# A change to a kernel

A Trainium2 kernel in raw Bass. Each change is traced through the code before it is run; then its result is given, and at the end why.

## The inputs

From the reference program:

~~~python
kernel_name = 'mk_xattn_ffn_d4_seqx_r4_d018c2'
~~~

The reference program's inputs, by name, type and shape:

~~~text
x: float32 [8, 256, 256]
ctx_1024: float32 [8, 256, 256]
mask_BxS2_bk0: bool [8, 256]
mask_Bx1xSxS2_bf0: bool [8, 1, 256, 256]
L0_xattn_Wk: float32 [256, 256]
L0_xattn_Wq: float32 [256, 256]
L0_xattn_Wv: float32 [256, 256]
L0_xattn_Wo: float32 [256, 256]
L0_ffn_gate_w: float32 [256, 8]
L0_ffn_w1: float32 [8, 256, 1024]
L0_ffn_b1: float32 [8, 1024]
L0_ffn_w2: float32 [8, 1024, 256]
L0_ffn_b2: float32 [8, 256]
L1_xattn_ln_x_w: float32 [256]
L1_xattn_ln_x_b: float32 [256]
L1_xattn_ln_l_w: float32 [256]
L1_xattn_ln_l_b: float32 [256]
L1_xattn_Wq: float32 [256, 512]
L1_xattn_Wkv: float32 [256, 1024]
L1_xattn_q_scale: float32 [64]
L1_xattn_k_scale: float32 [64]
L1_xattn_Wo: float32 [512, 256]
L1_xattn_ln_o_w: float32 [256]
L1_xattn_ln_o_b: float32 [256]
L1_ffn_W_in: float32 [256, 1024]
L1_ffn_b_in: float32 [1024]
L1_ffn_W_out: float32 [1024, 256]
L1_ffn_b_out: float32 [256]
L2_xattn_ln_media_w: float32 [256]
L2_xattn_ln_media_b: float32 [256]
L2_xattn_ln_lat_w: float32 [256]
L2_xattn_ln_lat_b: float32 [256]
L2_xattn_Wq: float32 [256, 512]
L2_xattn_Wk: float32 [256, 512]
L2_xattn_Wv: float32 [256, 512]
L2_xattn_Wout: float32 [512, 256]
L2_ffn_Wg: float32 [256, 8]
L2_ffn_bg: float32 [8]
L2_ffn_W1: float32 [8, 256, 512]
L2_ffn_b1: float32 [8, 512]
L2_ffn_W2: float32 [8, 512, 256]
L2_ffn_b2: float32 [8, 256]
L3_xattn_wq_w: float32 [256, 256]
L3_xattn_wq_b: float32 [256]
L3_xattn_wk_w: float32 [256, 256]
L3_xattn_wk_b: float32 [256]
L3_xattn_wv_w: float32 [256, 256]
L3_xattn_wv_b: float32 [256]
L3_xattn_wo_w: float32 [256, 256]
L3_xattn_wo_b: float32 [256]
L3_xattn_ln_g: float32 [256]
L3_xattn_ln_b: float32 [256]
L3_ffn_w1: float32 [1024, 256]
L3_ffn_b1: float32 [1024]
L3_ffn_w2: float32 [256, 1024]
L3_ffn_b2: float32 [256]
~~~

## The kernel

This version passes the check below. Parts that the changes do not touch are left out, as marked.

~~~python
import numpy as np
import concourse.bass as bass
import concourse.mybir as mybir
from contextlib import ExitStack
ACT = mybir.ActivationFunctionType
ALU = mybir.AluOpType
AX = mybir.AxisListType
F32 = mybir.dt.float32
F32R = mybir.dt.float32r
BF16 = mybir.dt.bfloat16
U8 = mybir.dt.uint8
I32 = mybir.dt.int32
MAGIC = 12582912.0
BIG = float(2.0 ** 123)
COLS = {}
ROWS = {}
def _lay_cols():
    o = 0
    for name, n in (("lxw", 2), ("lxb", 2), ("llw", 2), ("llb", 2), ("ks", 1), ("qs", 1),
                    ("mw", 2), ("mb", 2), ("zw", 2), ("zb", 2), ("bin", 8), ("bq", 2), ("even", 1), ("odd", 1)):
        COLS[name] = (o, n)
        o += n
    return o
def _lay_rows():
    o = 0
    for name, n in (("low", 256), ("lob", 256), ("bout", 256), ("bk", 256), ("bv", 256), ("bo", 256),
                    ("lng", 256), ("lnb", 256), ("fb1", 1024), ("fb2", 256), ("bg", 8)):
        ROWS[name] = (o, n)
        o += n
    return o
NCOL = _lay_cols()
NROW = _lay_rows()
class Flag:
    def __init__(self, sem, step=1, base=0):
        self.sem, self.step, self.base = sem, step, base
    def after(self, n):
        return Flag(self.sem, self.step, self.base + n * self.step)
class Seat:
    def __init__(self, e, sem):
        self.e, self.sem, self.n, self.met = e, sem, 0, {}
    def wait_ge(self, flag, n):
        value = flag.base + n * flag.step
        if n > 0 and self.met.get(id(flag.sem), 0) < value:
            self.e.wait_ge(flag.sem, value)
            self.met[id(flag.sem)] = value
    def mark(self, ins):
        ins.then_inc(self.sem, 1)
        self.n += 1
        return self.n
    def settle(self, n=None):
        n = self.n if n is None else n
        if self.met.get(id(self.sem), 0) < n:
            self.e.wait_ge(self.sem, n)
            self.met[id(self.sem)] = n
    def chain(self, ins):
        self.mark(ins)
        self.settle()
class Turns:
    def __init__(self, banks, takers):
        self.banks, self.takers = banks, takers
        self.at = {k: i for i, k in enumerate(takers)}
    def bank(self, k):
        return self.banks[self.at[k] % len(self.banks)]
    def before(self, k):
        i = self.at[k] - len(self.banks)
        return self.takers[i] if i >= 0 else None
def region(base, own=F32):
    state = [0]
    def take(words, dt=own, **dims):
        v = base[:, state[0]:state[0] + words]
        state[0] += words
        assert state[0] <= base.shape[1], (state[0], base.shape)
        if dt is not own:
            v = v.bitcast(dt)
        if dims:
            names = list(dims)
            v = v.rearrange("p (" + " ".join(names) + ") -> p " + " ".join(names),
                            **{k: dims[k] for k in names[1:]})
        return v
    return take
def tiles(v):
    return [v[:, i, :] for i in range(v.shape[1])]
def wview(dram):
    return dram.rearrange("(k p) n -> p k n", p=128)
class Core:
    def __init__(self, nc, io, out, ctx):
# ... lines 87 to 115 left out
        self.banks = [ctx.enter_context(nc.psum_tensor(f"bank{i}", [128, 512], F32)) for i in range(8)]
        self.ids = sb("ids", [128, 2, 16], I32)
        self.gates = sb("gates", [128, 2, 16])
        self.scratch = {n: nc.dram_tensor(n, shape, F32, kind="Internal").ap()
                        for n, shape in (("sorted_h0", (23 * 128, 258)), ("sorted_h2", (39 * 128, 258)),
                                         ("given_y0", (2048 + 23 * 128, 256)), ("given_y2", (4096 + 39 * 128, 256)))}
    def sb(self, name, shape, dt=F32):
        return self.ctx.enter_context(self.nc.sbuf_tensor(name, shape, dt))
    def arena(self, name, words, dt=F32):
        if self.scope is None:
            self.scope = ExitStack()
        return self.scope.enter_context(self.nc.sbuf_tensor(name, [128, words], dt))
    def leave(self):
        self.scope.close()
        self.scope = None
    def flag(self, name, events=0, step=1):
        if name not in self.flags:
            self.flags[name] = Flag(self.ctx.enter_context(self.nc.semaphore(name)), step)
            self.used[name] = 0
        f = self.flags[name].after(self.used[name])
        self.used[name] += events
        return f
    def dma(self, name, events=1):
        return self.flag("d_" + name, events, 16)
    def col(self, name, j=0):
        o, _ = COLS[name]
        return self.cols[:, o + j:o + j + 1]
    def row(self, name):
        o, n = ROWS[name]
        return self.rows[:, o:o + n]
    def bank(self, i):
        return self.banks[i][:, :]
    def stats(self, v, dst, src, t, flag=None):
        v.chain(v.e.bn_stats(self.st[:, t % 8, :], src))
        ins = v.e.bn_aggr(dst, self.st[:, t % 8, :])
        if flag is not None:
            ins.then_inc(flag.sem, 1)
    def rstd(self, g, dst, var, n, flag, eps=1e-5, op=ALU.add):
        g.chain(g.e.tensor_scalar(dst, var, eps, None, op))
        g.e.tensor_tensor(dst, dst, self.nhalf[:, 0:n], ALU.pow).then_inc(flag.sem, 1)
    def residual(self, v, t, src, heir, flag=None):
        if flag is None:
            v.chain(v.e.tensor_tensor(self.X[:, t, :], src, self.X[:, t, :], ALU.add))
        else:
            v.e.tensor_tensor(self.X[:, t, :], src, self.X[:, t, :], ALU.add).then_inc(flag[0].sem, 1)
            v.wait_ge(*flag)
        if heir:
            self.stats(v, self.mv[:, t, :], self.X[:, t, :], t, self.stat_of[heir] if t % 4 == 3 else None)
class Fence:
    def __init__(self, k, own=("pe", "dv", "ac", "po")):
        self.flags = {n: k.flag("fence_" + n, 1) for n in own}
    def raise_(self, seat, name):
        seat.e.drain().then_inc(self.flags[name].sem, 1)
    def meet(self, seat, name):
        for n, f in self.flags.items():
            if n != name:
                seat.wait_ge(f, 1)
    def pass_(self, seat, name):
        self.raise_(seat, name)
        self.meet(seat, name)
class Norm:
    def __init__(self, k, tag, slots, affine=None, twice=False, fresh=False, hook=None):
        self.k, self.slots, self.affine, self.twice, self.fresh, self.hook = k, slots, affine, twice, fresh, hook
        self.source = None
        self.stat = k.flag("n_stat", 4)
        self.rsd = k.flag("n_rs", 4)
        self.tok = k.flag("n_tok", 4)
        self.tr = k.flag("n_tr", 8)
        self.ha = k.flag("n_ha", 4)
        self.hd = k.flag("n_hd", 4)
        k.stat_of[tag] = self.stat
    def keep(self, t):
        return self.slots[t % len(self.slots)]
    def order(self):
        for i in range(6):
            for what, g in (("stat", i), ("norm", i - 1), ("turn", i - 2)):
                if 0 <= g < 4:
                    yield what, g
    def pe(self, t, behind=None):
        k = self.k
        for g in range(4):
# ... lines 197 to 199 left out
            for c in range(2):
# ... lines 201 to 203 left out
                for j in range(4):
                    ins = t.e.transpose(b[:, j * 128:(j + 1) * 128], self.keep(4 * g + j)[:, c * 128:(c + 1) * 128], k.ident[:, :])
                ins.then_inc(self.tr.sem, 1)
            if behind and g:
                behind(g - 1)
        if behind:
            behind(3)
    def dv(self, v, amid=None):
        k = self.k
        for what, g in self.order():
            T = range(4 * g, 4 * g + 4)
            if what == "stat" and self.source:
                self.source(v, g)
            elif what == "stat" and self.fresh:
                v.wait_ge(k.setup.x[g], 1)
                for t in T:
# ... lines 220 to 225 left out
            elif what == "norm":
# ... lines 227 to 231 left out
                for t in T:
                    ins = v.e.tensor_scalar(self.keep(t), k.X[:, t, :], k.mv[:, t, 0:1], k.rs[:, t:t + 1], ALU.subtract, ALU.mult)
                ins.then_inc(self.tok.sem, 1)
                if amid and g == 0:
                    amid()
            elif what == "turn":
                if self.hook:
                    v.wait_ge(self.tok, g + 1)
                    for t in T:
                        self.hook(v, t, self.keep(t))
                v.wait_ge(self.tr, 2 * g + 2)
                o, i = k.HT[:, 1, g * 512:(g + 1) * 512], k.bank((2 * g + 1) % 4)
# ... lines 244 to 262 left out
    def po(self, g):
        k, eps = self.k, 1e-5
        for j in range(4):
            dst, var = k.rs[:, 4 * j:4 * j + 4], k.mv[:, 4 * j:4 * j + 4, 1]
            g.wait_ge(self.stat, j + 1)
            if self.twice:
                g.chain(g.e.tensor_scalar(dst, var, 1.0 + eps, eps * eps, ALU.mult, ALU.add))
            else:
                g.chain(g.e.tensor_scalar(dst, var, eps, None, ALU.add))
            g.e.tensor_tensor(dst, dst, k.nhalf[:, 0:4], ALU.pow).then_inc(self.rsd.sem, 1)
    def ready(self, seat, t):
        seat.wait_ge(self.ha, t // 4 + 1)
        seat.wait_ge(self.hd, t // 4 + 1)
class Setup:
    def __init__(self, k):
# ... lines 278 to 313 left out
    def po(self, g):
        g.wait_ge(self.made, 1)
    def factors(self, g):
        k = self.k
        g.wait_ge(self.cst_, 1)
        k.rstd(g, k.crs[:, :], k.cmv[:, :, 1], 16, self.crs)
    def dv(self, v):
        k = self.k
        v.e.memset(k.onesbb[:, :], 1.0)
        v.e.memset(k.onesf[:, :], 1.0)
        v.e.memset(k.nhalf[:, :], -0.5).then_inc(self.made.sem, 1)
    def group_dv(self, v, g):
        v.wait_ge(self.tr, 2 * g + 2)
        v.e.tensor_copy(self.k.ctxT[:, 1, g * 512:(g + 1) * 512], self.k.bank(4 + (2 * g + 1) % 4)).then_inc(self.cd.sem, 1)
# ... lines 328 to 344 left out
    def ac(self, a):
        c = self.k.io["ctx"].rearrange("(t p) d -> p t d", p=128)
        for g in range(4):
            a.e.dma_start(self.ctx0[:, 4 * g:4 * g + 4, :], c[:, 4 * g:4 * g + 4, :]).then_inc(self.ctx[g].sem, 16)
    def group_ac(self, a, g):
        a.wait_ge(self.tr, 2 * g + 1)
        a.e.activation(self.k.ctxT[:, 0, g * 512:(g + 1) * 512], self.k.bank(4 + (2 * g) % 4), ACT.Copy).then_inc(self.ca.sem, 1)
    def pe(self, t):
        t.wait_ge(self.idn, 1)
    def group_pe(self, t, g):
        k = self.k
        t.wait_ge(self.ctx[g], 1)
        for c in range(2):
            b = k.bank(4 + (2 * g + c) % 4)
            if g >= 2:
                t.wait_ge(self.ca if c == 0 else self.cd, g - 1)
            for j in range(4):
                ins = t.e.transpose(b[:, j * 128:(j + 1) * 128], self.ctx0[:, 4 * g + j, c * 128:(c + 1) * 128], k.ident[:, :])
            ins.then_inc(self.tr.sem, 1)
    def between(self, g):
        return (0, 1, 2) if g == 0 else (3,) if g == 1 else ()
class Layer0Attention:
    QUADS = 32
# ... lines 368 to 399 left out
    def step(self, n):
        b, q = divmod(n, 4)
        a, z = [], []
        if b < 7:
            a += {0: [("K", b + 1, 0)], 1: [("Q", b + 1, 0)], 3: [("V", b + 1, 0)]}.get(q, [])
        if q >= 2 and 1 <= b:
            z += [("ot", b - 1, 0), ("ot", b - 1, 1)] if q == 2 else [("on", b - 1, 0)]
        if q == 1 and b >= 2:
            z += [("out", b - 2, 0)]
        return a, z
    def free(self, t, key):
        was = self.T.before(key)
        if was is None:
            return
        kind, i, j = was
        if kind == "unit":
            q, x = divmod(i, 4)
# ... lines 417 to 432 left out
    def heads(self, n):
        b, q = divmod(n, 4)
        c, o = divmod(q, 2)
        return b, c, o, [8 * c + 2 * x + o for x in range(4)]
# ... lines 437 to 441 left out
        if kind in ("K", "Q"):
# ... lines 443 to 473 left out
    def pe(self, t):
# ... lines 475 to 481 left out
        for n, (mid, end) in enumerate(self.steps):
# ... lines 483 to 486 left out
            for x in range(4):
# ... lines 488 to 491 left out
                if 0 <= u < 4 * self.QUADS:
                    T = k.bank(self.T.bank(("unit", u, 0)))
# ... lines 494 to 516 left out
    def values(self, t, n):
# ... lines 518 to 523 left out
        O = self.k.bank(4)
# ... lines 525 to 528 left out
        ins.then_inc(self.pved.sem, 1)
    def turn_out(self, seat, u):
        seat.wait_ge(self.turned, u + 1)
        seat.wait_ge(self.pved, u // 4)
    def ac_piece(self, a, kind, b, j):
        k = self.k
# ... lines 535 to 549 left out
    def ac(self, a):
# ... lines 551 to 555 left out
        for n, (mid, end) in enumerate(self.steps):
# ... lines 557 to 573 left out
            for p in end:
                self.ac_piece(a, *p)
            if n >= 3 and n % 2:
                b, h = divmod((n - 3) // 2, 2)
                a.wait_ge(self.pved, n - 1)
# ... lines 579 to 639 left out
    def po(self, g):
        self.norm.po(g)
        self.k.setup.factors(g)
    def sp(self, s):
        pass
class Experts:
    SHIFTED, SELECTED, PLACED, KNOWN, GATED = 1, 2, 3, 4, 5
    def __init__(self, k, tag, heir, ff, topk, nt, temp, bias, nwb):
# ... lines 648 to 652 left out
        A = k.arena(tag + "a", 14880)
# ... lines 654 to 728 left out
    def biased(self, i):
        return i - 2 if 2 <= i < 18 else None
    def logits_pe(self, t, g):
        k, bk = self.k, self.k.bank(7)
        t.wait_ge(k.setup.gates, 2)
        self.norm.ready(t, 4 * g)
        for i in range(4 * g, 4 * g + 4):
            for c in range(2):
                ins = t.e.matmul(bk[:, i * 8:(i + 1) * 8], k.HT[:, c, i * 128:(i + 1) * 128], self.gw[:, c, :], start=c == 0, stop=c == 1)
        if g == 3:
            ins.then_inc(self.logits.sem, 1)
    def turn_pe(self, t, i):
        k, x = self.k, self.xs[i % 3]
        T = k.bank(6 + i % 2)
# ... lines 743 to 784 left out
    def over(self, x):
        return x.rearrange("p (t o) -> p t o", o=1).to_broadcast([128, 16, 8])
# ... lines 787 to 828 left out
    def route(self, v):
# ... lines 830 to 855 left out
        T = nb[cur]
# ... lines 857 to 904 left out
    def turn_dv(self, v, i):
        k = self.k
        v.wait_ge(self.xt_t, i + 1)
        v.wait_ge(self.up_q, (i - 1) * self.nq)
        for other in self.beside:
            other.block_dv(v, i, k.bank(6 + i % 2))
        if self.biased(i) is not None:
            v.e.tensor_copy(self.GT[i % 3][0:8, :], k.bank(6 + i % 2)[0:8, 256:384])
        v.e.tensor_copy(self.place[:, i:i + 1], self.xs[i % 3][:, 256:257].bitcast(I32))
        v.e.tensor_copy(self.xT[i % 2], k.bank(6 + i % 2)[:, 0:256].rearrange("p (k n) -> p k n", k=2)).then_inc(self.xt_d.sem, 1)
# ... lines 915 to 932 left out
    def load_w(self, s, i):
        w = self.w[i % self.nwb]
        s.wait_ge(self.routing, self.KNOWN)
        s.wait_ge(self.dn, i - self.nwb + 1)
        x = s.e.value_load(self.ex[0:1, i:i + 1], min_val=0, max_val=7)
        s.e.dma_start(w[:, 0:self.nw].rearrange("p (o n) -> p o n", o=1),
                      self.pack[bass.ds(x, 1), :, :].rearrange("o p n -> p o n")).then_inc(self.aw[i % self.nwb].sem, 16)
    def load_x(self, s, i):
        s.wait_ge(self.sc, self.n)
        s.wait_ge(self.xt_t, i - 2)
        s.wait_ge(self.xt_d, i - 2)
        s.e.dma_start(self.xs[i % 3], self.h[i * 128:(i + 1) * 128, :]).then_inc(self.ax[i % 3].sem, 16)
    def sp(self, s):
        self.fence.meet(s, "sp")
        s.e.dma_start(self.b2[0:8, :], self.b2d).then_inc(self.a_b2.sem, 16)
        for other in self.beside:
            other.ahead_sp(s)
        for i in range(self.nwb):
            self.load_w(s, i)
        for i in range(5):
            self.load_x(s, i)
        for i in range(self.nt):
            if i + 5 < self.nt:
                self.load_x(s, i + 5)
            if i + self.nwb < self.nt:
                self.load_w(s, i + self.nwb)
    def sp_finish(self, s):
        for i in range(3):
            s.wait_ge(self.ay[i], len(range(i, self.nt, 3)))
        for g in range(4):
            for c in range(self.topk):
                first = c * 2048 + g * 512
                s.e.dma_start(self.Y[c][:, 4 * g:4 * g + 4, :], self.y[first:first + 512, :].rearrange("(t p) n -> p t n", p=128)
                              ).then_inc(self.ag[self.topk * g + c].sem, 16)
class Perceiver:
    N = 128
    def __init__(self, k, which, heir, affine_x, affine_z):
        self.k, self.which, self.heir, self.affine_x = k, which, heir, affine_x
        wb = region(k.WB[:, 4096:8208])
        keep = wb(2048)
        r = region(k.arena(f"p{which}f", 14848))
        self.norm = Norm(k, f"p{which}", tiles(keep.rearrange("p (t d) -> p t d", t=8)), affine_z, twice=True)
        self.K, self.Q = [r(1024, c=2, n=512) for _ in range(2)], [r(512, c=2, n=256) for _ in range(2)]
        self.V = [r(1024, t=4, n=256) for _ in range(2)]
        self.P = [r(512) for _ in range(4)]
        self.mb, self.mk = [r(512) for _ in range(2)], r(512, dt=U8)
        self.xn = r(512, t=2, d=256)
        self.kn = [r(512) for _ in range(3)]
        self.PT = [[r(1024, k=4, n=256) for _ in range(2)] for _ in range(2)]
        self.xT = [wb(512, c=2, n=256) for _ in range(2)]
        self.OT = wb(1024, c=4, n=256)
        self.sm, self.rc, self.mx = k.small[:, 512:516], k.small[:, 516:520], k.small[:, 520:524]
        self.ss = [k.small[:, 528 + 8 * i:536 + 8 * i] for i in range(3)]
        self.qs8 = k.small[:, 524:525]
        if which == 1:
            self.a_mk = k.dma("mk", 1)
            self.masked = k.flag("p_masked", 8)
        self.ax = k.dma("px", 8)
        f = k.flag
        self.scored, self.maxed, self.exped, self.scaled = (f(n, 128) for n in ("scored", "maxed", "exped", "scaled"))
        self.turned, self.pt, self.recips, self.pved = f("turned", 128), f("pt", 128), f("recip", 128), f("pved", 32)
        self.oev = f("oev", 16)
        self.cxn, self.cxt, self.cxe = f("p_cxn", 8), f("p_cxt", 8), f("p_cxe", 8)
        self.mm, self.vmm, self.val = f("p_mm", 48), f("p_vmm", 32), f("p_val", 32)
        self.made = f("hi" if which == 1 else "lo", 48)
        self.opm, self.opx = f("outp", 8), f("res", 8)
        if which == 1:
            self.sq, self.ssd, self.rn, self.nrm, self.zt = (f(n, 48) for n in ("p_sq", "p_ss", "p_rn", "p_nrm", "ztr"))
            self.ost, self.orn, self.oy, self.oa = f("ost", 8), f("orn", 8), f("oy", 8), f("oa", 8)
            self.mzero = f("p_mzero", 1)
        self.fence = Fence(k)
        kq, out = ((0, 0.5, 1.5, 2.5, 3), (0, 0.5, 1, 2.5, 3, 4)) if which == 1 else ((0, 0.5), (0, 0.5, 1))
        steps = ((0, kq), (1, kq), (3, kq), (4, (0, 0.5)), (5, (0, 0.5)))
        self.agenda = {}
        for g in range(16):
            if g > 0 and g % 2 == 0:
                self.spread(8 * g + 6, out, "out", g // 2 - 1, 0)
            if g < 15:
                for j, (at, parts) in enumerate(steps):
                    self.spread(8 * g + at, parts, "make", g + 1, j)
            if g == 0 or g % 2 == 1 and g < 13:
                self.spread(8 * g + 6, (0, 0.5, 1), "context", 1 if g == 0 else g // 2 + 2, 0)
        self.early = [("context", 0, 0, s) for s in range(3)] + [("make", 0, j, s) for j, s in ((0, 0), (3, 0), (3, 1))]
        self.first = []
        for x in range(20):
            for j, (at, parts) in enumerate(steps):
                if x / 2 - at in parts and ("make", 0, j, parts.index(x / 2 - at)) not in self.early:
                    self.first.append(("make", 0, j, parts.index(x / 2 - at)))
        self.last = [("out", 7, 0, s) for s in range(len(out))]
        takes_m, takes_u, takes_n = [], [], []
        for i in range(-1, 2 * self.N + 9):
            for kind, g, j, s in (self.early + self.first if i < 0 else self.pieces(i / 2) if i < 2 * self.N + 8 else self.last):
                key = (kind, g, j)
                if s == (1 if kind == "context" else 0):
                    takes_m.append(key)
                if which == 1 and kind == "make" and j < 3:
                    if s == 1:
                        takes_n.append(key)
                    if s == 3:
                        takes_u.append(key)
                if which == 1 and kind == "out" and s == 3:
                    takes_n.append(key)
        self.M = Turns((6, 7) if which == 1 else (5, 6, 7), takes_m)
        self.U, self.Z = Turns((5,), takes_u), Turns((0, 1, 2), takes_n)
        k.leave()
    def spread(self, at, parts, *what):
        for s, part in enumerate(parts):
            self.agenda.setdefault(at + part, []).append((*what, s))
    def pieces(self, at):
        return self.agenda.get(at, ())
    def weights(self, W, ready):
        self.wq, self.wk, self.wv, self.wo = W
        self.ready_w = ready
    def of_unit(self, u):
        g, r = divmod(u, 8)
        return g, r // 4, r // 2 % 2, r % 2
    def free_m(self, t, key):
        was = self.M.before(key)
        if was is None:
            return
        kind, g, j = was
        if kind == "context":
            t.wait_ge(self.cxe, g + 1)
        elif kind == "out":
            t.wait_ge(self.opx if self.which == 2 else self.oy, g + 1)
        elif j >= 3:
            t.wait_ge(self.val, 2 * g + j - 2)
        else:
            t.wait_ge(self.nrm if self.which == 1 else self.made, 3 * g + j + 1)
    def free_z(self, seat, key):
        was = self.Z.before(key)
        if was is None:
            return
        kind, g, j = was
        if kind == "out":
            seat.wait_ge(self.opx, g + 1)
        else:
            seat.wait_ge(self.zt, 3 * g + j + 1)
    def rows_of(self, seat, b, j):
        k = self.k
        if j == 0:
            seat.wait_ge(self.cxe, b + 1)
            return self.xT[b % 2]
        self.norm.ready(seat, 2 * b)
        return k.HT[:, :, b * 256:b * 256 + 256]
    def pe_piece(self, t, kind, g, j, s):
        k, key = self.k, (kind, g, j)
        if kind == "context":
            if s == 1:
                bk = k.bank(self.M.bank(key))
                self.free_m(t, key)
                t.wait_ge(self.cxn, g + 1)
                for c in range(2):
                    for i in range(2):
                        ins = t.e.transpose(bk[:, (2 * c + i) * 128:(2 * c + i + 1) * 128], self.xn[:, i, c * 128:(c + 1) * 128], k.ident[:, :])
                ins.then_inc(self.cxt.sem, 1)
        elif kind == "out":
            if s < 2:
                bk = k.bank(self.M.bank(key))
                if s == 0:
                    self.free_m(t, key)
                    t.wait_ge(self.oev, 2 * g + 2)
                for c in range(4):
                    ins = t.e.matmul(bk[:, s * 256:(s + 1) * 256], self.OT[:, c, s * 128:(s + 1) * 128], self.wo[:, c, :],
                                     start=c == 0, stop=c == 3)
                if s == 1:
                    ins.then_inc(self.opm.sem, 1)
        elif s == 0:
            b, hg = divmod(g, 2)
            at = slice(hg * 256, hg * 256 + 256)
            bk = k.bank(self.M.bank(key))
            self.free_m(t, key)
            t.wait_ge(*self.ready_w)
            half = (0, 1, 1, 0, 1)[j]
            x = self.rows_of(t, b, half)
            w = (self.wk, self.wk, self.wq, self.wv, self.wv)[j]
            if j >= 3 or self.which == 1:
                for i in range(2):
                    for c in range(2):
# ... lines 1112 to 1118 left out
        elif s == 3:
            z, T, e = self.kn[self.Z.bank(key)], k.bank(5), 3 * g + j
            was = self.U.before(key)
            if was is not None:
                t.wait_ge(self.made, 3 * was[1] + was[2] + 1)
            t.wait_ge(self.nrm, e + 1)
            for c in range(2):
                for i in range(2):
                    ins = t.e.transpose(T[:, (2 * c + i) * 128:(2 * c + i + 1) * 128], z[:, i * 256 + c * 128:i * 256 + (c + 1) * 128], k.ident[:, :])
            ins.then_inc(self.zt.sem, 1)
    def pe(self, t):
        k = self.k
# ... lines 1131 to 1137 left out
        for i in range(0, self.N + 4, 2):
# ... lines 1139 to 1141 left out
            for x in range(2):
# ... lines 1143 to 1146 left out
                if 0 <= u < self.N:
                    T = k.bank(2 + u % 2)
# ... lines 1149 to 1152 left out
                    ins.then_inc(self.turned.sem, 1)
            if i % 4 == 2 and 0 <= i - 6 < self.N:
                self.values(t, (i - 6) // 4)
        for p in self.last:
            self.pe_piece(t, *p)
    def scores(self, t, i):
        k = self.k
        g, c, a, o = self.of_unit(i)
        rows = slice(64 * o, 64 * o + 64)
        t.wait_ge(self.made, 3 * g + 3)
        t.wait_ge(self.maxed if self.which == 1 else self.exped, i - 1)
        t.e.matmul(k.bank(i % 2), self.Q[g % 2][rows, c, a * 128:(a + 1) * 128], self.K[g % 2][rows, c, :],
                   start=True, stop=True).then_inc(self.scored.sem, 1)
    def values(self, t, n):
        k = self.k
        g, c = divmod(n, 2)
        t.wait_ge(self.oev, g)
        t.wait_ge(self.pt, 4 * n + 4)
        t.wait_ge(self.val, 2 * g + 2)
        for j in range(4):
            for o in range(2):
                h = 2 * c + o
                ins = t.e.matmul(k.bank(4)[64 * o:64 * o + 64, c * 256:c * 256 + 256], self.V[g % 2][:, j, h * 64:(h + 1) * 64],
                                 self.PT[n % 2][o][:, j, :], start=j == 0, stop=j == 3)
        ins.then_inc(self.pved.sem, 1)
    def ac_piece(self, a, kind, g, j, s):
        k, key = self.k, (kind, g, j)
        if kind == "context":
            if s == 2:
                w, bias = self.affine_x
# ... lines 1183 to 1190 left out
                ins.then_inc(self.cxe.sem, 1)
        elif kind == "make" and j >= 3:
            if s == 1:
                pair = j - 3
# ... lines 1195 to 1198 left out
        elif kind == "make" and self.which == 1:
            e = 3 * g + j
            if s == 1:
                self.free_z(a, key)
                a.wait_ge(self.mm, e + 1)
                a.e.activation(self.kn[self.Z.bank(key)], k.bank(self.M.bank(key)), ACT.Square).then_inc(self.sq.sem, 1)
            elif s == 4:
                a.wait_ge(self.zt, e + 1)
                a.wait_ge(self.scored, 8 * (g - 1))
                T = k.bank(5).rearrange("p (c n) -> p c n", c=2)
                dst, scale = (self.K[g % 2][:, :, j * 256:(j + 1) * 256], k.col("ks")) if j < 2 else (self.Q[g % 2], self.qs8)
                a.e.activation(dst, T, ACT.Copy, scale=scale).then_inc(self.made.sem, 1)
    def ac(self, a):
# ... lines 1212 to 1218 left out
        for i in range(0, self.N + 4, 2):
            for x in range(2):
                if i < self.N:
                    m = (i + x) % 4
                    P = self.P[m]
                    a.wait_ge(self.maxed, i + x + 1)
                    if self.which == 1:
                        ins = a.e.activation(P, P, ACT.Exp, scale=-1.0, bias=self.mx[:, m:m + 1], accum_out=self.sm[:, m:m + 1])
                    else:
# ... lines 1228 to 1230 left out
            for x in range(2):
# ... lines 1232 to 1234 left out
                u = i - 2 + x
                if 0 <= u < self.N:
                    _, _, h, o = self.of_unit(u)
                    a.wait_ge(self.turned, u + 1)
                    a.wait_ge(self.pved, u // 4 - 1)
                    a.e.activation(self.PT[u // 4 % 2][o][:, :, h * 128:(h + 1) * 128], k.bank(2 + u % 2).rearrange("p (k n) -> p k n", k=4),
                                   ACT.Copy).then_inc(self.pt.sem, 1)
            if i % 8 == 2 and 0 <= i - 10 < self.N:
                b, hg = divmod((i - 10) // 8, 2)
                a.wait_ge(self.pved, (i - 10) // 4 + 2)
                a.wait_ge(self.opm, b)
                a.e.activation(self.OT[:, 2 * hg:2 * hg + 2, :], k.bank(4).rearrange("p (c n) -> p c n", c=2), ACT.Copy).then_inc(self.oev.sem, 1)
    def dv_piece(self, v, kind, g, j, s):
        k, key = self.k, (kind, g, j)
        if kind == "context":
            if s == 0:
                v.wait_ge(self.ax, g + 1)
                v.wait_ge(k.setup.crs, 1)
                for i in range(2):
                    t = 2 * g + i
                    ins = v.e.tensor_scalar(self.xn[:, i, :], self.xn[:, i, :], k.cmv[:, t, 0:1], k.crs[:, t:t + 1], ALU.subtract, ALU.mult)
                ins.then_inc(self.cxn.sem, 1)
        elif kind == "out":
            if self.which == 2:
                if s == 2:
                    bk = k.bank(self.M.bank(key))
                    v.wait_ge(self.opm, g + 1)
                    k.residual(v, 2 * g, bk[:, 0:256], self.heir)
                    k.residual(v, 2 * g + 1, bk[:, 256:512], self.heir, (self.opx, g + 1))
                return
            bk = k.bank(self.M.bank(key))
            if s == 2:
                v.wait_ge(self.opm, g + 1)
                k.stats(v, k.mv2[:, 2 * g, :], bk[:, 0:256], 0)
                k.stats(v, k.mv2[:, 2 * g + 1, :], bk[:, 256:512], 1, self.ost)
            elif s == 3:
                y = self.kn[self.Z.bank(key)]
                v.wait_ge(self.ost, g + 1)
                v.wait_ge(self.orn, g + 1)
                self.free_z(v, key)
                for i in range(2):
                    t = 2 * g + i
                    ins = v.e.tensor_scalar(y[:, i * 256:(i + 1) * 256], bk[:, i * 256:(i + 1) * 256], k.mv2[:, t, 0:1], k.rs[:, t:t + 1],
                                            ALU.subtract, ALU.mult)
                ins.then_inc(self.oy.sem, 1)
            elif s == 5:
                y = self.kn[self.Z.bank(key)]
                v.wait_ge(self.oa, g + 1)
                k.residual(v, 2 * g, y[:, 0:256], self.heir)
                k.residual(v, 2 * g + 1, y[:, 256:512], self.heir, (self.opx, g + 1))
        elif j < 3:
            e = 3 * g + j
            if self.which == 1 and s == 1:
                v.wait_ge(self.sq, e + 1)
                v.wait_ge(self.nrm, e - 2)
                v.e.tensor_reduce(self.ss[e % 3], self.kn[self.Z.bank(key)].rearrange("p (h d) -> p h d", h=8), AX.X, ALU.add).then_inc(self.ssd.sem, 1)
            elif self.which == 1 and s == 2:
                v.wait_ge(self.rn, e + 1)
                v.wait_ge(self.ssd, e + 1)
                z = self.kn[self.Z.bank(key)].rearrange("p (h d) -> p h d", h=8)
                v.e.tensor_tensor(z, k.bank(self.M.bank(key)).rearrange("p (h d) -> p h d", h=8),
                                  self.ss[e % 3].rearrange("p (h o) -> p h o", o=1).to_broadcast([128, 8, 64]), ALU.mult).then_inc(self.nrm.sem, 1)
            elif self.which == 2 and s == 1:
                v.wait_ge(self.mm, e + 1)
                v.wait_ge(self.scored, 8 * (g - 1))
                T = k.bank(self.M.bank(key)).rearrange("p (c n) -> p c n", c=2)
                if j < 2:
                    ins = v.e.tensor_copy(self.K[g % 2][:, :, j * 256:(j + 1) * 256], T)
                else:
                    ins = v.e.tensor_scalar(self.Q[g % 2], T, 0.125, None, ALU.mult)
                ins.then_inc(self.made.sem, 1)
    def dv(self, v):
        k = self.k
        self.fence.pass_(v, "dv")
        v.chain(v.e.tensor_scalar(self.qs8, k.col("qs"), 8.0, None, ALU.mult))
        if self.norm.source:
            self.early_dv(v)
            self.norm.dv(v)
        else:
            self.norm.dv(v, lambda: self.early_dv(v))
        for p in self.first:
            self.dv_piece(v, *p)
        for i in range(0, self.N + 4, 2):
# ... lines 1318 to 1327 left out
                    v.e.reciprocal(self.rc[:, m:m + 1], self.sm[:, m:m + 1]).then_inc(self.recips.sem, 1)
                    v.wait_ge(self.recips, u + 1)
                    v.e.tensor_scalar(P, P, self.rc[:, m:m + 1], None, ALU.mult).then_inc(self.scaled.sem, 1)
            for at in (i + 1, i + 1.5):
                for p in self.pieces(at):
                    self.dv_piece(v, *p)
        for p in self.last:
            self.dv_piece(v, *p)
    def early_dv(self, v):
        for p in self.early:
            self.dv_piece(v, *p)
    def largest(self, v, u):
        k, m = self.k, u % 4
        v.wait_ge(self.scored, u + 1)
        if self.which == 1:
            b = u // 16
            v.wait_ge(self.masked, b + 1)
            v.wait_ge(self.turned, u - 3)
            v.e.tensor_tensor_reduce(self.P[m], k.bank(u % 2), self.mb[b % 2], -1.0, 3.0e38, ALU.add, ALU.min,
                                     self.mx[:, m:m + 1]).then_inc(self.maxed.sem, 1)
        else:
            v.wait_ge(self.exped, u - 3)
            v.e.tensor_reduce(self.mx[:, m:m + 1], k.bank(u % 2), AX.X, ALU.max, negate=True).then_inc(self.maxed.sem, 1)
    def po_piece(self, q, kind, g, j, s):
        k = self.k
        if kind == "make" and j < 3 and s == 1:
            e = 3 * g + j
            v = self.ss[e % 3]
            q.wait_ge(self.ssd, e + 1)
            k.rstd(q, v, v, 8, self.rn, eps=1e-24, op=ALU.max)
        elif kind == "make" and j == 3 and s == 1 and g % 2 == 1 and g < 15:
            self.mask(q, g // 2 + 1)
        elif kind == "out" and s == 2:
            q.wait_ge(self.ost, g + 1)
            k.rstd(q, k.rs[:, 2 * g:2 * g + 2], k.mv2[:, 2 * g:2 * g + 2, 1], 2, self.orn)
        elif kind == "out" and s == 4:
            y = self.kn[self.Z.bank((kind, g, j))]
            q.wait_ge(self.oy, g + 1)
            for i in range(2):
                v = y[:, i * 256:(i + 1) * 256]
                q.chain(q.e.tensor_tensor(v, v, k.row("low"), ALU.mult))
                ins = q.e.tensor_tensor(v, v, k.row("lob"), ALU.add)
                if i == 0:
                    q.chain(ins)
            ins.then_inc(self.oa.sem, 1)
    def mask(self, q, b):
        q.wait_ge(self.a_mk, 1)
        q.wait_ge(self.mzero, 1)
        q.wait_ge(self.maxed, 16 * (b - 1))
        q.e.tensor_scalar(self.mb[b % 2][:, 0:256], self.mk[:, b * 256:(b + 1) * 256], 1.0, BIG, ALU.subtract, ALU.mult).then_inc(self.masked.sem, 1)
    def po(self, q):
        self.fence.pass_(q, "po")
        if self.which == 1:
            q.wait_ge(self.k.setup.rows, 1)
            for b in range(2):
                ins = q.e.memset(self.mb[b][:, 256:512], 0.0)
            ins.then_inc(self.mzero.sem, 1)
            self.mask(q, 0)
        self.norm.po(q)
        if self.which == 1:
            for p in self.first:
                self.po_piece(q, *p)
            for i in range(2 * self.N + 8):
                for p in self.pieces(i / 2):
                    self.po_piece(q, *p)
            for p in self.last:
                self.po_piece(q, *p)
    def load_context(self, s, b):
        s.wait_ge(self.cxt, b)
        s.e.dma_start(self.xn, self.k.io["ctx"][b * 256:(b + 1) * 256, :].rearrange("(t p) d -> p t d", p=128)).then_inc(self.ax.sem, 16)
    def sp_first(self, s):
        self.fence.meet(s, "sp")
        self.load_context(s, 0)
        if self.which == 1:
            s.e.dma_start(self.mk, self.k.io["mask1"].to_broadcast([128, 2048])).then_inc(self.a_mk.sem, 16)
    def sp(self, s):
        for b in range(1, 8):
            self.load_context(s, b)
class Beside:
    def ahead_sp(self, s):
        pass
    def first_pe(self, t):
        pass
    def first_dv(self, v):
        pass
    def amid_pe(self, t, n):
        pass
    def amid_dv(self, v, n):
        pass
    def block_pe(self, t, i, bank):
        pass
    def block_dv(self, v, i, bank):
        pass
    def step_dv(self, v, i):
        pass
class Layer1Ffn(Beside):
    def __init__(self, k, heir):
        self.k, self.heir = k, heir
        AR = k.arena("f1a", 14336)
# ... lines 1427 to 1444 left out
    def weights(self, WI, WO, ready):
        self.WI, self.WO, self.ready_w = WI, WO, ready
    def absmax(self, v, t, s):
        v.mark(v.e.tensor_reduce(self.am[:, t:t + 1], s, AX.X, ALU.max, apply_absolute_value=True))
# ... lines 1449 to 1483 left out
    def spread_pe(self, t, dst, nth):
        k, b = self.k, self.k.bank(7)
        t.wait_ge(self.amax, nth)
        t.wait_ge(self.amb, 2 * nth - 2)
        t.e.transpose(b[0:1, 0:128], dst, k.ident[:, :]).then_inc(self.amt.sem, 1)
        t.wait_ge(self.amr, nth)
        t.e.matmul(b[:, 256:257], k.onesf[0:1, :], dst[0:1, :], start=True, stop=True).then_inc(self.amt.sem, 1)
    def spread_dv(self, v, dst, src, nth):
        b = self.k.bank(7)
        v.settle()
        v.e.tensor_reduce(dst, src, AX.X, ALU.max).then_inc(self.amax.sem, 1)
        v.wait_ge(self.amt, 2 * nth - 1)
        v.e.tensor_reduce(dst[0:1, :], b[0:1, 0:128], AX.X, ALU.max).then_inc(self.amr.sem, 1)
        v.wait_ge(self.amt, 2 * nth)
        v.e.tensor_copy(dst, b[:, 256:257]).then_inc(self.amb.sem, 1)
        v.wait_ge(self.amb, 2 * nth - 1)
# ... lines 1500 to 1521 left out
    def parts(self, v, n):
        u, hi, lo = self.xr[n % 2], self.XP[:, :, n, 0, :], self.XP[:, :, n, 1, :]
        v.chain(v.e.tensor_scalar(hi, u, MAGIC, None, ALU.subtract))
        v.e.scalar_tensor_tensor(out=lo, in0=u, scalar=MAGIC, in1=hi, op0=ALU.subtract, op1=ALU.subtract).then_inc(self.hq.sem, 1)
    def rounded(self, v, i):
        h = self.hid[i // 4][:, i % 4 * 2:i % 4 * 2 + 2, :]
        v.wait_ge(self.hrd, i + 1)
        v.e.tensor_scalar(h, h, MAGIC, self.sc[:, 5:6], ALU.subtract, ALU.mult).then_inc(self.hidq.sem, 1)
    def dv(self, v):
# ... lines 1531 to 1542 left out
        for n in range(4):
            for f in range(8):
                if f == 2 and n < 3:
                    v.wait_ge(self.xrd, n + 1)
                    self.parts(v, n + 1)
# ... lines 1548 to 1590 left out
    def po(self, g):
        self.fence.pass_(g, "po")
        self.norm.po(g)
class Layer3Attention(Beside):
    def __init__(self, k, heir):
# ... lines 1596 to 1614 left out
        for i in range(10):
            for what, b in (("Q", i), ("C", i - 1), ("O", i - 2)):
                if 0 <= b < 8:
                    walk.append((what, b))
        self.R = Turns((4, 5, 6, 7, 0, 1, 2, 3), walk)
        k.leave()
    def places(self, free):
        r = region(free.rearrange("p t d -> p (t d)"))
        self.Ks, self.Vs = ([r(512, a=2, n=256) for _ in range(2)] for _ in range(2))
        self.mk = r(1024, dt=U8, t=16, n=256)
    def weights(self, W, ready):
        (self.wq, self.wk, self.wv, self.wo), self.ready_w = W, ready
    def free(self, t, key):
        was = self.R.before(key)
        if was is not None:
            what, b = was
            t.wait_ge({"Q": self.qb, "C": self.ca, "O": self.od}[what], b + 1)
    def keys_pe(self, t, b):
        k, lo = self.k, b * 256
        t.wait_ge(*self.ready_w)
        for h, w, flag, was in ((0, self.wk, self.km, self.kb), (1, self.wv, self.vm, self.vb)):
            bk = k.bank(2 * (b % 2) + h)
            t.wait_ge(was, b - 1)
            for a in range(2):
                for c in range(2):
                    ins = t.e.matmul(bk[:, a * 256:(a + 1) * 256], k.ctxT[:, c, lo + a * 128:lo + (a + 1) * 128], w[:, c, :],
                                     start=c == 0, stop=c == 1)
            ins.then_inc(flag.sem, 1)
    def first_pe(self, t):
        for b in range(2):
            self.keys_pe(t, b)
    def amid_pe(self, t, n):
        k, b = self.k, n
        if b < 8:
            K, V = self.Ks[b % 2], self.Vs[b % 2]
# ... lines 1650 to 1661 left out
    def keys_dv(self, v, b):
        k = self.k
        for h, dst, bias, done, flag in ((0, self.Ks, "bk", self.km, self.kb), (1, self.Vs, "bv", self.vm, self.vb)):
            v.wait_ge(done, b + 1)
            v.wait_ge(self.am, b - 1)
            bk = k.bank(2 * (b % 2) + h)
            v.e.tensor_tensor(dst[b % 2], bk.rearrange("p (a n) -> p a n", a=2),
                              k.row(bias).rearrange("p (o n) -> p o n", o=1).to_broadcast([128, 2, 256]), ALU.add).then_inc(flag.sem, 1)
    def first_dv(self, v):
        for b in range(2):
            self.keys_dv(v, b)
    def amid_dv(self, v, n):
        k, b = self.k, n
        if b < 8:
            v.wait_ge(self.am, b + 1)
            v.e.tensor_tensor(self.As[b].rearrange("p (c n) -> p c n", c=2), k.bank(6)[:, 0:256].rearrange("p (c n) -> p c n", c=2),
                              k.blk[:, :].rearrange("p (o n) -> p o n", o=1).to_broadcast([128, 2, 128]), ALU.mult).then_inc(self.ad.sem, 1)
        if b + 2 < 8:
            self.keys_dv(v, b + 2)
    def step_dv(self, v, i):
        if i == 0:
            v.wait_ge(self.a_m, 1)
            v.mark(v.e.tensor_reduce(self.pen, self.mk, AX.X, ALU.max))
        elif i == 1:
            v.settle()
            v.e.tensor_scalar(self.pen, self.pen, -3.0e38, 3.0e38, ALU.mult, ALU.mult).then_inc(self.penned.sem, 1)
# ... lines 1688 to 1782 left out
    def rows_of(self, b):
        return [self.ys[2 * b % 6 + a] for a in range(2)]
# ... lines 1785 to 1802 left out
    def ahead_sp(self, s):
        s.e.dma_start(self.mk, self.k.io["mask0"].rearrange("(t p) n -> p t n", p=128)).then_inc(self.a_m.sem, 16)
class Layer3Ffn(Beside):
    SEGS = 25
    def __init__(self, k):
# ... lines 1808 to 1834 left out
        for step in range(3 * 15 + self.SEGS):
            for t in range(16):
                if step - 3 * t in (8, 20):
                    takes.append((t, 0 if step - 3 * t == 8 else 1))
        self.T = Turns((4, 5), takes)
        k.leave()
    def weights(self, w1, w2, ready):
        self.w, self.ready_w = (w1, w2), ready
    def walk(self):
        for step in range(3 * 15 + self.SEGS):
            for t in range(16):
                if 0 <= step - 3 * t < self.SEGS:
                    yield t, step - 3 * t
    def block_pe(self, t, i, bank):
        if i == 6:
            t.wait_ge(self.wsum, 2)
            for j in range(2):
                ins = t.e.matmul(bank[:, 510 + j:511 + j], self.k.onesf[:, :], self.sc[:, 4 * j:4 * j + 1], start=True, stop=True)
            ins.then_inc(self.wmm.sem, 1)
    def block_dv(self, v, i, bank):
        e, sc = v.e, self.sc
        if i == 6:
            v.wait_ge(self.wmm, 1)
            for j in range(2):
                ins = e.tensor_scalar(sc[:, 4 * j + 2:4 * j + 3], bank[:, 510 + j:511 + j], 1.0 / 262144.0, 1e-5, ALU.mult, ALU.max)
            ins.then_inc(self.wsc.sem, 1)
# ... lines 1861 to 1881 left out
    def pe(self, t):
        k = self.k
        self.fence.pass_(t, "pe")
        for i, s in self.walk():
            if s in (8, 20):
                j = 0 if s == 8 else 1
                d = (self.xb, self.hb)[j][i % 3]
                T = k.bank(self.T.bank((i, j))).bitcast(BF16)
                was = self.T.before((i, j))
                if was is not None:
                    t.wait_ge(self.q[was[1]]["ev"], was[0] + 1)
                t.wait_ge(self.q[j]["out"], i + 1)
                for c in range(8 if j else 2):
# ... lines 1895 to 1913 left out
    def ac(self, a):
        k = self.k
        self.fence.pass_(a, "ac")
        for i, s in self.walk():
# ... lines 1918 to 1932 left out
            elif s in (9, 21):
                T = k.bank(self.T.bank((i, j))).bitcast(BF16)
# ... lines 1935 to 1962 left out
                e.tensor_scalar(c[:, 1:2], c[:, 1:2], c[:, 0:1], 1e-5, ALU.mult, ALU.max).then_inc(q["cut"].sem, 1)
# ... lines 1964 to 2004 left out
    def sp(self, s):
        k = self.k
        s_out = k.dma("out", 4)
        ov = k.out.rearrange("(t p) d -> p t d", p=128)
        for g in range(4):
            s.wait_ge(self.res, 4 * g + 4)
            s.e.dma_start(ov[:, 4 * g:4 * g + 4, :], k.X[:, 4 * g:4 * g + 4, :]).then_inc(s_out.sem, 16)
        s.wait_ge(s_out, 4)
class Weights:
    def __init__(self, k, base, after):
        self.k, self.base, self.after, self.loads = k, region(base), after, []
    def place(self, name, parts):
        flag = self.k.dma(name, len(parts))
        views = []
        for src, words, dims in parts:
            views.append(self.base(words, **dims))
            self.loads.append((views[-1], src, flag))
        return views, (flag, len(parts))
    def sp(self, s):
        self.after.meet(s, "sp")
        for view, src, flag in self.loads:
            s.e.dma_start(view, src).then_inc(flag.sem, 16)
def build(nc, io, out):
    ctx = ExitStack()
    with ctx:
# ... lines 2030 to 2039 left out
        def part(name, words, **dims):
            return wview(io[name]), words, dims
# ... lines 2042 to 2064 left out
        own = {n: ctx.enter_context(nc.semaphore("own_" + n)) for n in ("pe", "dv", "ac", "po", "sp")}
        @block.tensor
        def _(eng):
            seat = Seat(eng, own["pe"])
            for stage in stages:
                stage.pe(seat)
        @block.vector
        def _(eng):
            seat = Seat(eng, own["dv"])
            for stage in stages:
                stage.dv(seat)
        @block.scalar
        def _(eng):
            seat = Seat(eng, own["ac"])
            for stage in stages:
                stage.ac(seat)
        @block.gpsimd
        def _(eng):
            seat = Seat(eng, own["po"])
            for stage in stages:
                stage.po(seat)
        @block.sync
        def _(eng):
            seat = Seat(eng, own["sp"])
            for load in loads:
                load(seat)
def _constants():
    c = np.zeros((128, 978), np.float32)
# ... lines 2093 to 2105 left out
def kernel(**inputs):
# ... lines 2107 to 2109 left out
    def pc(v):
        return v.reshape(-1, 128).T
    def by_quads(w):
        return w.reshape(2, 4, 2, 16, 256).transpose(0, 2, 1, 3, 4).reshape(256, 256)
    def blank(topk, nt):
        v = np.zeros((nt * 128, 258), np.float32)
        v[:, 256:258].view(np.int32)[:] = topk * 2048 + np.arange(nt * 128, dtype=np.int32)[:, None]
        return v
    def pack(w1, w2, b1):
        w1, w2, b1 = a[w1], a[w2], a[b1]
        return np.concatenate([w1.reshape(8, 2, 128, -1).transpose(0, 2, 1, 3).reshape(8, 128, -1),
                               w2.reshape(8, -1, 128, 256).transpose(0, 2, 1, 3).reshape(8, 128, -1),
                               b1.reshape(8, -1, 128).transpose(0, 2, 1)], axis=2)
    cols = np.concatenate([
        pc(a["L1_xattn_ln_x_w"]), pc(a["L1_xattn_ln_x_b"]), pc(a["L1_xattn_ln_l_w"]), pc(a["L1_xattn_ln_l_b"]),
        pc(np.tile(a["L1_xattn_k_scale"], 2)), pc(np.tile(a["L1_xattn_q_scale"], 2)),
# ... lines 2126 to 2147 left out
    for name, v in data.items():
        v = np.ascontiguousarray(v)
        arrays["in_" + name] = v
        io[name] = nc.dram_tensor("in_" + name, v.shape, mybir.dt.from_np(v.dtype), kind="ExternalInput").ap()
    out = nc.dram_tensor("out_0", (2048, 256), F32, kind="ExternalOutput").ap()
# ... lines 2153 to 2156 left out
~~~

## The check

Each version is built for the chip and then run in the instruction-level simulator with its race detector on. The run must end, and the outputs must be finite and agree with the reference within bounds. A version can fail by a data race, a semaphore race, a deadlock, NaN or inf, wrong values, a read of memory that it has not written, or a refusal by the build. The simulator fills memory that was never written with NaN and refuses most reads of bytes that still belong to an earlier tile. The race detector takes semaphore waits and drains, with what follows from them, as order. Queue order serves between TensorE's matmuls and transposes, except in the row-tile case below; on another engine it does not order a compute instruction's write after an earlier compute instruction's read, whatever the distance. It also counts as data races, when nothing orders them, two engines on one PSUM bank and 32-partition quadrant, reads included; two matmuls from different row tiles of one tiling mode into one bank and quadrant; and two Pool instructions in which different Q7 cores both read or both write the same 16 partitions, the cores being counted from each operand's start partition. A wait on an engine's compute instruction covers its earlier compute instructions. Most reads of SBUF or PSUM bytes last written under another tensor's name are refused, padding included.

## Change 1, to the kernel above

~~~diff
--- before.py
+++ after.py
@@ -978,6 +978,7 @@
         self.mb, self.mk = [r(512) for _ in range(2)], r(512, dt=U8)
         self.xn = r(512, t=2, d=256)
         self.kn = [r(512) for _ in range(3)]
+        self.y = [keep[:, i * 512:(i + 1) * 512] for i in range(2)]
         self.PT = [[r(1024, k=4, n=256) for _ in range(2)] for _ in range(2)]
         self.xT = [wb(512, c=2, n=256) for _ in range(2)]
         self.OT = wb(1024, c=4, n=256)
@@ -1001,7 +1002,7 @@
             self.ost, self.orn, self.oy, self.oa = f("ost", 8), f("orn", 8), f("oy", 8), f("oa", 8)
             self.mzero = f("p_mzero", 1)
         self.fence = Fence(k)
-        kq, out = ((0, 0.5, 1.5, 2.5, 3), (0, 0.5, 1, 2.5, 3, 4)) if which == 1 else ((0, 0.5), (0, 0.5, 1))
+        kq, out = ((0, 0.5, 1.5, 2.5, 3), (0, 0.5, 1, 2.5, 6, 7)) if which == 1 else ((0, 0.5), (0, 0.5, 1))
         steps = ((0, kq), (1, kq), (3, kq), (4, (0, 0.5)), (5, (0, 0.5)))
         self.agenda = {}
         for g in range(16):
@@ -1011,7 +1012,7 @@
                 for j, (at, parts) in enumerate(steps):
                     self.spread(8 * g + at, parts, "make", g + 1, j)
             if g == 0 or g % 2 == 1 and g < 13:
-                self.spread(8 * g + 6, (0, 0.5, 1), "context", 1 if g == 0 else g // 2 + 2, 0)
+                self.spread(8 * g + 4, (0, 2.5, 3), "context", 1 if g == 0 else g // 2 + 2, 0)
         self.early = [("context", 0, 0, s) for s in range(3)] + [("make", 0, j, s) for j, s in ((0, 0), (3, 0), (3, 1))]
         self.first = []
         for x in range(20):
@@ -1030,8 +1031,6 @@
                         takes_n.append(key)
                     if s == 3:
                         takes_u.append(key)
-                if which == 1 and kind == "out" and s == 3:
-                    takes_n.append(key)
         self.M = Turns((6, 7) if which == 1 else (5, 6, 7), takes_m)
         self.U, self.Z = Turns((5,), takes_u), Turns((0, 1, 2), takes_n)
         k.leave()
@@ -1063,11 +1062,7 @@
         was = self.Z.before(key)
         if was is None:
             return
-        kind, g, j = was
-        if kind == "out":
-            seat.wait_ge(self.opx, g + 1)
-        else:
-            seat.wait_ge(self.zt, 3 * g + j + 1)
+        seat.wait_ge(self.zt, 3 * was[1] + was[2] + 1)
     def rows_of(self, seat, b, j):
         k = self.k
         if j == 0:
@@ -1268,17 +1263,17 @@
                 k.stats(v, k.mv2[:, 2 * g, :], bk[:, 0:256], 0)
                 k.stats(v, k.mv2[:, 2 * g + 1, :], bk[:, 256:512], 1, self.ost)
             elif s == 3:
-                y = self.kn[self.Z.bank(key)]
+                y = self.y[g % 2]
                 v.wait_ge(self.ost, g + 1)
                 v.wait_ge(self.orn, g + 1)
-                self.free_z(v, key)
+                v.wait_ge(self.opx, g - 1)
                 for i in range(2):
                     t = 2 * g + i
                     ins = v.e.tensor_scalar(y[:, i * 256:(i + 1) * 256], bk[:, i * 256:(i + 1) * 256], k.mv2[:, t, 0:1], k.rs[:, t:t + 1],
                                             ALU.subtract, ALU.mult)
                 ins.then_inc(self.oy.sem, 1)
             elif s == 5:
-                y = self.kn[self.Z.bank(key)]
+                y = self.y[g % 2]
                 v.wait_ge(self.oa, g + 1)
                 k.residual(v, 2 * g, y[:, 0:256], self.heir)
                 k.residual(v, 2 * g + 1, y[:, 256:512], self.heir, (self.opx, g + 1))
@@ -1361,7 +1356,7 @@
             q.wait_ge(self.ost, g + 1)
             k.rstd(q, k.rs[:, 2 * g:2 * g + 2], k.mv2[:, 2 * g:2 * g + 2, 1], 2, self.orn)
         elif kind == "out" and s == 4:
-            y = self.kn[self.Z.bank((kind, g, j))]
+            y = self.y[g % 2]
             q.wait_ge(self.oy, g + 1)
             for i in range(2):
                 v = y[:, i * 256:(i + 1) * 256]
~~~

### Trace

1. The diff, hunk by hunk.
 - `self.y`: two 512-word views of `keep`, words 0..1023 of the 2048 that also form the Norm slots (`tiles(keep... t=8)`, 256 words each). y[0] is slots 0,1 and y[1] is slots 2,3.
 - `out` parts for which==1: s=4 moves from +3 to +6, s=5 from +4 to +7.
 - Context: from offsets 6, 6.5, 7 to 4, 6.5, 7, so only s=0 (the DVE normalise of `xn`) moves earlier.
 - takes_n loses the "out" takers, so the `Z` rotation over `kn` changes.
 - `free_z` waits only on `zt`.
 - dv "out" s=3 writes `self.y[g % 2]` after `opx >= g-1`; s=5 and Pool s=4 use the same view.

2. Views and legality. `keep = wb(2048)`; `keep[:, i*512:(i+1)*512]` is a [128, 512] F32 slice, in range for i=0,1. Its users index `y[:, i*256:(i+1)*256]`, the width `kn` had. DVE writes SBUF from PSUM with one PSUM input; Pool works SBUF only. `self.y` is set for which==2 as well, but only which==1 reaches its uses. No memory is added. The tensor's name is that of `k.WB` both for Norm and for y, and DVE s=3 writes all 512 words before Pool or s=5 reads them.

3. Does y overwrite Norm slots that PE still reads? Norm's `keep(t)` writes slots; PE transposes them and increments `tr`. The last Norm use of slots 0..3 is t=8..11 (group 2). DVE's `norm.dv` contains "turn" for every g, with `v.wait_ge(self.tr, 2 * g + 2)`, up to tr>=8 at g=3. That covers all PE reads of the slots, and it precedes `self.first` and the main loop on DVE. Norm's slot writes are DVE's own, and PE's transposes waited for them. The ACT work of Norm reads banks into HT, by the printed names. Closed by that wait.

4. Does anything else use those words, such as the next stage's weights in WB[4096:8208]? During this stage `wb` hands out later words to xT and OT: 2048+2·512+1024 = 4096 of 4112. The next stage's users start behind its fence. The last s=5 is in `self.last`, before DVE's next fence. Closed.

5. y turnover. s=3 for g waits `opx >= g-1`. opx is incremented once per g by s=5's second residual, so opx >= g-1 means g' = g-2 finished, the previous holder of y[g%2]. Pool's reads and writes of g-2 ended in `oa`, which s=5 awaited. s=3 of g=2 waits opx>=1: g=0 done. Is s=5 of g-2 earlier on DVE? out g'=G//2-1 starts at 8G+6, G even; period 16; s=5 at +7. Yes, so no hang.

6. Within one g: s=3 at +2.5 increments `oy`; Pool s=4 waits `oy >= g+1`, runs two chained ops per half, and its final add increments `oa`. The final add of the second half reads what the mult wrote, settled by `chain`. DVE s=5 waits `oa >= g+1`. A wait on an engine's compute instruction covers its earlier compute instructions. In order.

7. Does the later s=4/s=5 move hold anything up? `free_m` for a successor of "out" waits `oy`, from s=3, unmoved. The takers of M use s==0 for "out" and s==1 for context; neither time moves (out 0, context 6.5). So the M rotation is unchanged. opx no longer gates `free_z`. Others that wait `opx` in which==1: the `y` wait and s=5's second residual, on its own increment; `free_m` only for which==2. `residual` feeds `mv` and the heir's stat, used by the next stage. `last` holds all six parts in order for g=7.

8. Mid agenda order. out g at base B=8G+6: s=5 now B+7 = 8(G+1)+5; s=4 at B+6 = 8(G+1)+4. Pool order: `po_piece` for make j<3 s==1 at 8g+0.5, 1.5, 3.5; out s==2 at B+1, out s==4 at B+6. Pool's s=4 waits `oy`, which DVE emits at B+2.5. At the same `at`, 8(G+1)+4, Pool's mask piece is j=3 s=1 at 4.5. `mask` waits `maxed >= 16(b-1)`, unaffected.

9. rs and mv2. Pool s=2 writes `k.rs[2g:2g+2]`, DVE s=3 reads them after `orn`. Stats reuse `st[:, 0]` and `st[:, 1]`, while residual uses `st[:, t % 8]`. With s=5 of g moved to B+7, and s=2 of g+1 at B+17, both lie on DVE. `stats` chains bn_stats then issues bn_aggr, which reads `st`. Does a later bn_stats write to the same st slot follow an earlier bn_aggr read with no wait? Residual order for g: t=2g then 2g+1; `v.chain` in the second stats marks a later instruction and settles on it, which covers the earlier aggr. The last aggr of s=5 reads st[(2g+1)%8]; the next st writer is s=2 of g+1, slot 0, then slot 1. For g=0, slot 1: the chain of slot 0's bn_stats settles after that aggr. For g=4, t=9%8=1 likewise. For slot 0, the s=5 reader t=2g is covered by the second chain. s=2's aggr of slot 1, before s=5 of g=0 writes slot 0 then 1: `v.wait_ge(self.ost, g + 1)` covers it.

10. Z rotation. takers: make j<3 at s==1, order e=0,1,2,...; `kn` slot = e%3 if the agenda orders takers by e: offsets 0.5, 1.5, 3.5. So kn[e%3]; before e is e-3. ACT s=1 waits `zt >= (e-3)+1`. PE's transposes of e-3 read kn; DVE's reduce and multiply of e-3 precede via `nrm`, which PE awaits before `zt`. zt count: PE s==3 emits in e order (offsets 2.5, 3.5, 5.5), so the value names e-3. Closed. No hang: e-3 is one g earlier, and its s=3 sits 8 earlier.

11. The U takers come at s==3 and are unchanged. kn slots no longer carry "out", and `ss[e % 3]` keeps its own guard `nrm >= e-2`.

12. Context s=0 moves to 8g+4. It waits `ax >= b+1` and writes `xn` in place, then PE transposes at 6.5 after `cxn`. `xn` is one buffer: `load_context(b)` waits `cxt >= b`, so the load of b follows PE's transposes of b-1. Context b runs at G=0 (b=1), then G=1,3,..,11 (b=2..7). Is the transposition of b-1 earlier than s=0 of b? For b=2: 8+4=12 against b=1's PE at 6.5. For b=3: 28 against 14.5. So the load completes and DVE cannot wait for ever. The `tensor_scalar` writes what the DMA loaded, behind `ax`. `ax` increments: one DMA at a time, since the next waits for `cxt`, which implies `ax`.

13. Does DVE at 8g+4 stall others in a cycle? It waits only on `ax` and `crs`; `ax` needs SP and PE's earlier `cxt`. At b=1, PE's early context 0 gives cxt=1. SP's own order in `sp` is printed; the weight loads placed around it are in lines left out and keep their order. At the same time step, dv pieces order by insertion: `out` s=4 where there is one, make j=1 s=4 and j=3 s=0 (dv does nothing in these), and context. The ACT piece s=2 remains at +7.

14. DVE pairing at the moved s=5: 8(G+1)+5 falls beside make j=4, context s=0 at 8(G+1)+4 with G+1 odd. DVE waits `oa`, from Pool at `at` 8(G+1)+4. Pool there needs `oy` (issued) and, earlier in its queue, `ssd` for e at 8(G+1)+0.5..3.5. DVE's s=1 reductions for those precede at the same times. PE and ACT pieces feeding them sit at earlier or equal steps. No cycle. DVE's X write in s=5 and the two-half multiply keep their waits.

15. Pool rule: the operands of these Pool instructions all start at partition 0, so the same core serves each; chained anyway. Forecast: nothing found fails. The riskiest new access is DVE's write of `self.y` over the Norm slots, closed by `v.wait_ge(self.tr, 2 * g + 2)` at g=3, and for reuse by `v.wait_ge(self.opx, g - 1)`.

Verdict before the run: it passes the check (chance of passing: 83 in 100).

### Result

The version passed the check. It also gave the right result on a Trainium2 chip.

## Why change 1 passed

A near version deadlocked:

~~~text
DeadlockException: Deadlock detected!
simulate(): machine quiescent with 41 timeline(s) still parked — deadlock:
  core 0 I-10395: parked on SemWait { wait: SyncWait { sync_type: semaphore, id: 179, ant_name: Some("p_sq"), wait_mode: sem_ge_imm, wait_value: Some(15), wait_reg: None }, receive_overhead_ns: 11 }
  core 0 I-15420: parked on SemWait { wait: SyncWait { sync_type: semaphore, id: 148, ant_name: Some("res"), wait_mode: sem_ge_imm, wait_value: Some(9), wait_reg: None }, receive_overhead_ns: 4 }
[cut]
~~~

From that version to this one:

~~~diff
--- before.py
+++ after.py
@@ -979,4 +979,5 @@
         self.xn = r(512, t=2, d=256)
         self.kn = [r(512) for _ in range(3)]
+        self.y = [keep[:, i * 512:(i + 1) * 512] for i in range(2)]
         self.PT = [[r(1024, k=4, n=256) for _ in range(2)] for _ in range(2)]
         self.xT = [wb(512, c=2, n=256) for _ in range(2)]
@@ -1031,6 +1032,4 @@
                     if s == 3:
                         takes_u.append(key)
-                if which == 1 and kind == "out" and s == 3:
-                    takes_n.append(key)
         self.M = Turns((6, 7) if which == 1 else (5, 6, 7), takes_m)
         self.U, self.Z = Turns((5,), takes_u), Turns((0, 1, 2), takes_n)
@@ -1064,9 +1063,5 @@
         if was is None:
             return
-        kind, g, j = was
-        if kind == "out":
-            seat.wait_ge(self.opx, g + 1)
-        else:
-            seat.wait_ge(self.zt, 3 * g + j + 1)
+        seat.wait_ge(self.zt, 3 * was[1] + was[2] + 1)
     def rows_of(self, seat, b, j):
         k = self.k
@@ -1269,8 +1264,8 @@
                 k.stats(v, k.mv2[:, 2 * g + 1, :], bk[:, 256:512], 1, self.ost)
             elif s == 3:
-                y = self.kn[self.Z.bank(key)]
+                y = self.y[g % 2]
                 v.wait_ge(self.ost, g + 1)
                 v.wait_ge(self.orn, g + 1)
-                self.free_z(v, key)
+                v.wait_ge(self.opx, g - 1)
                 for i in range(2):
                     t = 2 * g + i
@@ -1279,5 +1274,5 @@
                 ins.then_inc(self.oy.sem, 1)
             elif s == 5:
-                y = self.kn[self.Z.bank(key)]
+                y = self.y[g % 2]
                 v.wait_ge(self.oa, g + 1)
                 k.residual(v, 2 * g, y[:, 0:256], self.heir)
@@ -1362,5 +1357,5 @@
             k.rstd(q, k.rs[:, 2 * g:2 * g + 2], k.mv2[:, 2 * g:2 * g + 2, 1], 2, self.orn)
         elif kind == "out" and s == 4:
-            y = self.kn[self.Z.bank((kind, g, j))]
+            y = self.y[g % 2]
             q.wait_ge(self.oy, g + 1)
             for i in range(2):
~~~

The version holds because an `out` unit no longer takes a `kn` slot. Its result stays live from s=3 at +2.5 to s=5, which this change moves to +7.

The near version has that late s=5, but its Z rotation still counts `out`. First `out`, G=2, g=0: s=3 falls at 24.5 and, spread earlier, comes before make 4 j=0, also at 24.5. Takers then run out 0, e=12, e=13, e=14. With three slots, e=14 (s=1 at 27.5) needs out 0's slot. ACT's `free_z` waits on `opx`; DVE, in program order, waits for `sq` of e=14 at 27.5 before reaching out 0's s=5 at 29.

The message fits: `p_sq` >= 15 is e=14, and `res` >= 9 is likely `opx` at g+1=1 on a base of 8.

In the kernel before the change, s=5 came at +4, i.e. 26, before 27.5. Here the removed `takes_n.append(key)` and `seat.wait_ge(self.zt, 3 * was[1] + was[2] + 1)` make ACT depend only on the transposes. `self.y[g % 2]` with `v.wait_ge(self.opx, g - 1)` holds the result elsewhere. The deciding rule is in the code: each queue meets its waits in program order.

The trace in hindsight. The forecast was right. Step 10 decided it: takers are only e, the wait is `zt` of e-3, so no cycle through `opx`; step 7 noted "opx no longer gates `free_z`". Neither ran the old rotation with the late s=5, which is where the near version deadlocked.

Step 8 is false: "At the same `at`, 8(G+1)+4, Pool's mask piece is j=3 s=1 at 4.5". The mask piece runs only for odd make units (`g % 2 == 1`), and make g is spread from 8(g-1), so it falls at 8G+4.5 with G even, before that `out` begins; at 8(G+1)+4.5 Pool has no mask piece. The order on Pool stays consistent.

Step 4 rests in part on left-out lines of `build` for who else uses the buffer. The simulator pass settles the checker's doubts over reusing the Norm slots and moving context s=0; the chip run gave the right result separately.

To carry over. When a release step in a software pipeline is moved later, list the takers of its slot rotation in order and check that the taker that reuses the slot is not awaited, on the releasing engine's own queue, before the release.
